# A change to a kernel

A Trainium2 kernel in raw Bass. Each change is traced through the code before it is run; then its result is given, and at the end why.

## The inputs

From the reference program:

~~~python
kernel_name = 'mk_recurrent_d1_jaxref_r8_23be85'
~~~

The reference program's inputs, by name, type and shape:

~~~text
L0_attn_hidden_states: float32 [2, 1024, 512]
L0_attn_w_qkv: float32 [1536, 512]
L0_attn_q_ln_w: float32 [512]
L0_attn_q_ln_b: float32 [512]
L0_attn_k_ln_w: float32 [512]
L0_attn_k_ln_b: float32 [512]
L0_attn_w_out: float32 [512, 512]
L0_ffn_lora_A: float32 [8, 16, 512]
L0_ffn_lora_B: float32 [8, 512, 16]
L0_ffn_W: float32 [512, 512]
L0_ffn_bias: float32 [512]
L0_ffn_lora_weights: float32 [8]
~~~

## The kernel

This version passes the check below. Parts that the changes do not touch are left out, as marked.

~~~python
from contextlib import ExitStack
import concourse.bass as bass
from concourse import mybir
F32 = mybir.dt.float32
F32R = mybir.dt.float32r
BF16 = mybir.dt.bfloat16
ALU = mybir.AluOpType
ACT = mybir.ActivationFunctionType
AX = mybir.AxisListType
P = 128
B, S, D = 2, 1024, 512
H = 32
HD = D // H
DC = D // P
TILES = B * S // P
GT = 4
GROUPS = TILES // GT
SB = S // P
# ... lines 19 to 22 left out
QH = 4
QUADS = B * H // QH
BUFS = 3
PARTS = 3
N_ALIBI = 4 * PARTS
HALF = 64
# ... lines 29 to 34 left out
CW = 512
MASKED = -1e30
TB = 4
assert K_EXP <= HALF
UNITS = [(1, kb) for kb in (0, 7, 1, 6, 2, 5, 3, 4)] + [(0, kb) for kb in (0, 3, 1, 2)]
NU, NU1 = 12, 8
NPROB = 4
LAG = 2
def unit_cols(u):
    c, kb = UNITS[u]
    q0 = max(CW * c, P * kb)
    return q0, CW * (c + 1) - q0
# ... lines 47 to 69 stand in the diff
        at = [sum(cols[:u]) + cols[u] * (j + 1) / 2 for j in range(2)]
        for a in at:
            upto = round(NRED * a / sum(cols))
            out.append(range(done, upto))
            done = upto
    return out
# ... lines 76 to 132 stand in the diff
        sb = lambda name, shape, dt: ctx.enter_context(nc.sbuf_tensor(name, shape, dt))
        scratch = {(t, part): nc.dram_tensor(f"{t}{part + 1}_scratch", [B, D, S], F32R, kind="Internal").ap()
                   for t in "qk" for part in range(2)}
        alibi_r = nc.dram_tensor("alibi_scratch", [2, H, N_ALIBI, S], F32R, kind="Internal").ap()
        psum = ctx.enter_context(nc.psum_tensor("psum", [P, 8, 512], F32))
        bank = [psum[:, i, :] for i in range(8)]
        v_all = sb("v_all", [P, QUADS, SB, QH * HD], F32)
        z_all = sb("z_all", [P, TILES, D], F32)
        ident = sb("ident", [P, P], F32)
        mask_q = [sb(f"mask_q{i}", [P, 2 * P], BF16) for i in range(2)]
        mask_k = [sb(f"mask_k{i}", [P, 2, 2 * P], BF16) for i in range(2)]
        qT0 = sb("qT0", [P, 2, S], F32R)
# ... lines 145 to 151 stand in the diff
        attn = v_all
        at = [turner.full[i][:, :, :].rearrange("p a t -> p (a t)") for i in range(2)]
        staged = sem("staged")
        av = attn[:, :, :, :].rearrange("p (b m) k f -> p b m k f", b=B)
        def stage(pool, n, i, t):
            pool.tensor_copy(at[t % 2].rearrange("p (m f) -> p m f", f=QH * HD),
                             av[:, bass.ds((i >> 1) % B, 1), :, bass.ds((i % 2) * TB + t, 1), :]
                             .rearrange("p a m k f -> p (a m k) f")).then_inc(staged, 1)
        qT = [qT0] + [sb(f"qT{i}", [P, 2, S], F32R) for i in range(1, BUFS)]
        kT = [kT0] + [sb(f"kT{i}", [P, 2, S], F32R) for i in range(1, BUFS)]
# ... lines 162 to 168 stand in the diff
    FULL0, LO0, STORE0 = 4, 2, 32
    def __init__(self, nc, sem, sb, qk_bank, ident, scratch):
        self.nc, self.qk_bank, self.ident, self.scratch = nc, qk_bank, ident, scratch
        self.qk = [sb(f"qk{i}", [P, 2, 2, D], F32) for i in range(2)]
        self.full = [sb(f"full{i}", [P, 2, 2 * P], F32) for i in range(2)]
        self.part = [[sb(f"part{x + 1}_{i}", [P, 2, 2 * P], F32R) for i in range(2)] for x in range(2)]
# ... lines 175 to 181 left out
    def tensor(self, pe, n, par, k, pair):
        pe.wait_ge(self.qk_norm, (n >> 2) * 2 + 2)
        pe.wait_ge(self.qk_full, 2 * n - 2 + self.FULL0)
        for x in range(2):
            c = 2 * (k % 2) + x
            for t in range(2):
                mm = pe.transpose(self.qk_bank[par][:, (2 * x + t) * P:(2 * x + t + 1) * P],
                                  self.qk[pair][:, k // 2, t, c * P:(c + 1) * P], self.ident[:, :])
        mm.then_inc(self.qk_turned, 1)
    def scalar(self, act, n, par, k, pair):
# ... lines 192 to 200 left out
        act.activation(self.part[0][par][:, :, :], self.full[par][:, :, :], ACT.Copy).then_inc(self.qk_hi, 1)
    def gpsimd(self, pool, n, par, k, pair):
        pool.wait_ge(self.qk_hi, n + 1)
        pool.tensor_tensor(self.part[1][par][:, :, :], self.full[par][:, :, :], self.part[0][par][:, :, :].bitcast(F32),
                           ALU.subtract).then_inc(self.qk_lo, 1)
    def sync(self, sp, n, par, k, pair):
        t, c0 = "qk"[k // 2], 2 * (k % 2)
        row, tok = (n >> 4) % B, (n >> 2) % 4
        for x, (ready, start) in enumerate(((self.qk_hi, 0), (self.qk_lo, self.LO0))):
            sp.wait_ge(ready, n + 1 + start)
            dst = self.scratch[t, x][bass.ds(row, 1), c0 * P:(c0 + 2) * P, bass.ds(tok * 2 * P, 2 * P)].bitcast(F32)
# ... lines 212 to 218 left out
class QuadLoads:
    SEM = 16 * 2 * 2 * (len(TERMS) + 1)
    def __init__(self, sem, scratch, alibi, alibi_r, ones, low):
        self.scratch, self.alibi, self.alibi_r, self.ones, self.low = scratch, alibi.bitcast(BF16), alibi_r, ones, low
        self.loaded = [sem(f"qk_loaded{i}") for i in range(BUFS)]
# ... lines 224 to 258 left out
def project_stage(nc, sem, bank, turner, quad_in, v_all, z_all, ident, mask_q, mask_k, qT0, kT0, ones,
                  x_in, w_qkv, q_w, q_b, k_w, k_b, lora_a, lora_b, ffn_w, ffn_bias, lora_w):
    WG = 4
    with ExitStack() as ctx:
        sb = lambda name, shape, dt: ctx.enter_context(nc.sbuf_tensor(name, shape, dt))
# ... lines 264 to 306 left out
        z_done = sem("z_done")
        qk_stat = sem("qk_stat")
        qk_sd = sem("qk_sd")
# ... lines 310 to 317 stand in the diff
        LORA, SMALL = 16 * (1 + DC + 1), 16 * 5
        PREP = len(prep_bank)
        vt = v_all[:, :, :, :].rearrange("p (b m) k f -> p b m k f", b=B)
# ... lines 321 to 325 left out
        def units(g, t, first, unit):
            if not (first and t < 2):
# ... lines 328 to 330 left out
        with nc.Block() as block:
            @block.sync
            def _(sp):
# ... lines 334 to 353 left out
                def body(g, first, last):
                    for t in range(GT):
# ... lines 356 to 359 left out
                        if last and t == 1:
                            turner.stored(sp, SB)
                            sp.wait_ge(quad_in.alibi_in, 16)
                            quad_in.load(sp, 0, 0, qT0, kT0)
                            sp.wait_ge(quad_in.ones_set, quad_in.ROWS_SET)
# ... lines 365 to 367 left out
            def _(pool):
# ... lines 369 to 502 left out
            def _(v):
# ... lines 504 to 523 left out
                def x_split(n, par):
                    v.wait_ge(x_hi, n + 1)
                    v.tensor_tensor(xT_lo[par][:, :, :], turn_bank[par][:, :].rearrange("p (c t) -> p c t", c=DC),
                                    xT_hi[par][:, :, :].bitcast(F32), ALU.subtract).then_inc(x_lo, 1)
                def weights_lo(g):
                    for n in range(g * DC, (g + 1) * DC):
                        v.wait_ge(w_hi_done, n + 1)
                        v.tensor_tensor(wt_lo[:, n % DC, g * D:(g + 1) * D], prep_bank[n % PREP][:, :],
                                        wt_hi[:, n % DC, g * D:(g + 1) * D].bitcast(F32), ALU.subtract).then_inc(w_lo_done, 1)
# ... lines 533 to 553 left out
                before = chained[0]
                def body(g, first, last):
                    for t in range(GT):
# ... lines 557 to 563 left out
                        for i, ready in ((0, q_out), (1, k_out)):
                            v.wait_ge(ready, n + 1)
                            v.tensor_scalar(pair[:, i, t % 2, :], out_bank[i], -CLIP, CLIP, ALU.max, ALU.min).then_inc(qk_clip, 1)
# ... lines 567 to 574 left out
                        dst = vt[:, bass.ds(half, 1), :, bass.ds((g % 2) * GT + t, 1), :].rearrange("p a m k f -> p (a m k) f")
                        v.tensor_scalar(dst, out_bank[2].rearrange("p (m f) -> p m f", f=QH * HD), -CLIP, CLIP,
# ... lines 577 to 581 left out
                        for i in range(2):
                            ins = v.tensor_scalar(pair[:, i, t % 2, :], pair[:, i, t % 2, :], mv[:, i, 0:1], rs[:, i:i + 1],
                                                  ALU.subtract, ALU.mult)
                        ins.then_inc(qk_norm, 1)
                        v.wait_ge(z_out, n + 1)
# ... lines 587 to 593 stand in the diff
        prob = [sb(f"prob{i}", [P, QH, CW], F32) for i in range(NPROB)]
        oT = [sb(f"oT{i}", [P, CW], F32) for i in range(2)]
        top = sb("top", [P, 2, 2, SB + 4], F32)
        mcol = [sb(f"mcol{i}", [P, 2, 2, 2, 4], F32R) for i in range(2)]
        mrow = [sb(f"mrow{i}", [32, P], F32) for i in range(2)]
# ... lines 599 to 607 stand in the diff
        red_out = [sem(f"red_out{g}") for g in range(2)]
        red_done = sem("red_done")
        m_chain = sem("m_chain")
        m_cols = [sem(f"m_cols{c}") for c in range(2)]
        m_in = [sem(f"m_in{c}") for c in range(2)]
        rows_out = sem("rows_out")
        exp_out = [sem(f"exp_out{g}") for g in range(2)]
        exp_done = sem("exp_done")
        unit_seen = sem("unit_seen")
        masked = sem("masked")
        pv_done = sem("pv_done")
        o_taken = sem("o_taken")
        inv_done = sem("inv_done")
        wo_in = sem("wo_loaded")
# ... lines 622 to 629 stand in the diff
                for s in range(BUFS):
# ... lines 631 to 646 stand in the diff
                def send_rows(s, c):
                    for g in range(2):
                        for p in range(2):
                            r = HALF * g + R_MAX
                            j = 16 * g + 8 * p
                            sp.dma_start(qT[s][r:r + 2, p, c * CW:(c + 1) * CW].bitcast(F32).rearrange("x (b t) -> x b t", t=P),
                                         mrow[c][j:j + 8, :]).then_inc(m_in[c], 16)
                for k in range(2):
                    turner.sync(sp, *turner.last_pair(k))
                for s in range(1, BUFS):
                    quad_in.load_rows(sp, qT[s], kT[s])
# ... lines 658 to 678 stand in the diff
            @block.gpsimd
            def _(pool):
                for c in range(2):
                    pool.sem_inc(m_in[c], ROWS0)
                for k in range(2):
                    turner.gpsimd(pool, *turner.last_pair(k))
                for i in range(BUFS):
                    pool.memset(vq[i][:, :, :, :], 1.0).then_inc(v_filled, 1)
                pool.wait_ge(v_filled, BUFS)
                def copy_v(n, s):
                    pool.tensor_copy(vq[s][:, :, :, 0:HD], v_all[:, bass.ds(n, 1), :, :]
                                     .rearrange("p a k (h d) -> p (a k) h d", h=QH)).then_inc(v_copied, 1)
                for k in range(2, turner.UP):
                    turner.gpsimd(pool, *turner.last_pair(k))
                def step(n, s, i, left):
                    if left >= 1:
                        if left < FIRST:
                            pool.wait_ge(pv_done, unit_number(n - 2, 0, NU1) + PV0)
# ... lines 697 to 765 stand in the diff
                        if len(dst.shape) == 3:
                            src = src.unsqueeze(1).broadcast_to([HALF, n, cols])
                        return pe.matmul(dst, mask_q[j][rows, P * g:P * (g + 1)], src, start=start, stop=stop)
                    several = diag and n > 1
                    if several:
                        for j in range(2):
# ... lines 772 to 806 stand in the diff
                    q0, w = unit_cols(u)
                    first, final = (0, NU1 - 1) if c else (NU1, NU - 1)
                    if u == first and not (left == FIRST):
                        pe.wait_ge(o_taken, 2 * n + 1 + (u == NU1))
# ... lines 811 to 869 stand in the diff
                        if here and u == NU1:
                            pe.wait_ge(m_in[0], (n + 2) * ROWS_SEM + ROWS0)
                        quad = s if u < NU1 else (s + 1) % BUFS
                        if here:
                            exponents(n, quad, left, u, 0)
                        slots(SPREAD[2 * u])
                        if u >= LAG and has_unit(left, u - LAG):
                            if u - LAG == NU1:
# ... lines 878 to 892 stand in the diff
                def maxima(slot, banks, pieces):
                    p, qb, kc = pieces[0]
# ... lines 895 to 901 stand in the diff
                            dst, src = top[:, g, :, e], src.rearrange("r (p w) -> r p w", p=2)
                        else:
                            dst, src = top[:, g, :, 0:SB + 1:SB], src.rearrange("r (p e w) -> r p e w", p=2, e=2)
                        v.tensor_reduce(dst, src, AX.X, ALU.max).then_inc(red_done, 1)
                def split(c, chain, slots):
                    v.wait_ge(red_done, 2 * slots)
                    if c == 1:
                        v.tensor_tensor(top[:, :, :, 4:8], top[:, :, :, 4:8], top[:, :, :, 8:12], ALU.max).then_inc(m_chain, 1)
                        chain += 1
                        v.wait_ge(m_chain, chain)
                    m = top[:, :, :, 4 * c:4 * c + 4]
                    hi, lo = (mcol[c][:, :, :, x, :] for x in range(2))
                    v.tensor_scalar(hi, m, -1.0, None, ALU.mult).then_inc(m_chain, 1)
                    v.wait_ge(m_chain, chain + 1)
                    v.scalar_tensor_tensor(out=lo, in0=m, scalar=-1.0, in1=hi.bitcast(F32), op0=ALU.mult, op1=ALU.subtract)\
                     .then_inc(m_cols[c], 1)
# ... lines 918 to 951 stand in the diff
        sb = lambda name, shape, dt: ctx.enter_context(nc.sbuf_tensor(name, shape, dt))
        aT_hi = [sb(f"aT_hi{i}", [P, DC, P], F32R) for i in range(2)]
        aT_lo = [sb(f"aT_lo{i}", [P, DC, P], F32R) for i in range(2)]
# ... lines 955 to 959 left out
        turn_bank, out_bank = [bank[0], bank[1]], [bank[2], bank[3]]
# ... lines 961 to 979 left out
        with nc.Block() as block:
            @block.sync
            def _(sp):
# ... lines 983 to 993 left out
            def _(pool):
# ... lines 995 to 1000 left out
            def _(act):
                def cut(n, t):
                    act.wait_ge(a_turned, n + 1 + A0)
                    act.activation(aT_hi[t % 2][:, :, :], turn_bank[t % 2][:, :].rearrange("p (c t) -> p c t", c=DC),
                                   ACT.Copy).then_inc(a_hi, 1)
# ... lines 1006 to 1064 left out
    rows = _np.empty((2, H, N_ALIBI, S), _np.float32)
    for h in range(H):
        left = _np.float32(slopes[h])
# ... lines 1068 to 1086 left out
    rows = alibi_rows()
# ... lines 1088 to 1093 left out
~~~

## The check

Each version is built for the chip and then run in the instruction-level simulator with its race detector on. The run must end, and the outputs must be finite and agree with the reference within bounds. A version can fail by a data race, a semaphore race, a deadlock, NaN or inf, wrong values, a read of memory that it has not written, or a refusal by the build. The simulator fills memory that was never written with NaN and refuses most reads of bytes that still belong to an earlier tile. The race detector takes semaphore waits and drains, with what follows from them, as order. Queue order serves between TensorE's matmuls and transposes, except in the row-tile case below; on another engine it does not order a compute instruction's write after an earlier compute instruction's read, whatever the distance. It also counts as data races, when nothing orders them, two engines on one PSUM bank and 32-partition quadrant, reads included; two matmuls from different row tiles of one tiling mode into one bank and quadrant; and two Pool instructions in which different Q7 cores both read or both write the same 16 partitions, the cores being counted from each operand's start partition. A wait on an engine's compute instruction covers its earlier compute instructions. Most reads of SBUF or PSUM bytes last written under another tensor's name are refused, padding included.

## Change 1, to the kernel above

~~~diff
--- before.py
+++ after.py
@@ -47,23 +47,31 @@
 def is_diag(u):
     c, kb = UNITS[u]
     return kb >= 4 * c
-def unit_slots(u):
+def unit_pairs(u):
     return 2 if unit_cols(u)[1] > CW // 2 else 1
 DIAG1 = sum(is_diag(u) for u in range(NU1))
 DIAG = sum(is_diag(u) for u in range(NU))
 def diag_before(u):
     return sum(is_diag(x) for x in range(u))
-MAX0 = [[(0, 0, 0), (0, 4, 1), (1, 0, 0), (1, 4, 1)], [(0, 1, 0), (1, 1, 0)],
-        [(0, 2, 0)], [(1, 2, 0)], [(0, 3, 0)], [(1, 3, 0)]]
-MAX1 = [[(0, 4, 0)], [(1, 4, 0)], [(0, 5, 0)], [(1, 5, 0)], [(0, 5, 1), (1, 5, 1)], [(0, 6, 0)], [(1, 6, 0)],
-        [(0, 6, 1)], [(1, 6, 1)], [(0, 7, 0)], [(1, 7, 0)], [(0, 7, 1)], [(1, 7, 1)]]
-N0, N1 = len(MAX0), len(MAX1)
-LEAD = 3
+MAX = [[(0, 0, 0), (0, 4, 1), (1, 0, 0), (1, 4, 1)], [(0, 1, 0), (1, 1, 0)],
+       [(0, 2, 0)], [(1, 2, 0)], [(0, 3, 0)], [(1, 3, 0)],
+       [(0, 4, 0)], [(1, 4, 0)], [(0, 5, 0)], [(1, 5, 0)], [(0, 5, 1), (1, 5, 1)], [(0, 6, 0)], [(1, 6, 0)],
+       [(0, 6, 1)], [(1, 6, 1)], [(0, 7, 0)], [(1, 7, 0)], [(0, 7, 1)], [(1, 7, 1)]]
+NMAX, END0, END1 = len(MAX), 5, len(MAX) - 1
 def piece_cols(qb, kc):
     return min(CW, P * (qb + 1) - CW * kc)
-R1, R0, TURN_R, NRED = N1 - LEAD, N1 - LEAD + N0, N1 + N0 - 1, N1 + N0 + 1
-HEAD_R = N0 + LEAD
-PRE_R = NRED - 1
+HEAD = 9
+TURN_R, NRED = 18, NMAX + 1
+FIRST, LAST = QUADS, 0
+def slot_at(r):
+    i = HEAD + r - (r > TURN_R)
+    return 1 + i // NMAX, i % NMAX
+def slot_of_end(end):
+    return next(r for r in range(NRED) if r != TURN_R and slot_at(r)[1] == end)
+def has_slot(left, r):
+    return r == TURN_R or slot_at(r)[0] <= left or left == LAST and r in WO_SLOTS
+def has_unit(left, u):
+    return left < FIRST if u < NU1 else left >= 1
 def spread():
     out, done, cols = [], 0, [unit_cols(u)[1] for u in range(NU)]
     for u in range(NU):
@@ -76,57 +84,71 @@
 SPREAD = spread()
 assert SPREAD[-1].stop == NRED
 def after_slot(r):
-    return next(u for u in range(NU + 1) if u and SPREAD[2 * u - 1].stop > r)
-U_ROWS1 = after_slot(R1 + 2)
-U_ROWS0 = min(NU - 1, after_slot(R0 + 2))
+    return min(NU - 1, next((u for u in range(1, NU) if SPREAD[2 * u - 1].stop > r), NU - 1))
+ROWS_U = [after_slot(slot_of_end(end) + 2) for end in (END0, END1)]
+ROWS_Q = [slot_at(slot_of_end(end))[0] for end in (END0, END1)]
+assert ROWS_U[0] != ROWS_U[1]
+HEAD_ROWS = int(HEAD > END0)
 U_TAKE1 = NU1 - 1 + LAG
 U_TAKE0 = LAG - 1
-FULL_E = sum(unit_slots(u) for u in range(NU)) + 2
-STEP1_E = sum(unit_slots(u) for u in range(NU1))
-STEP0_E = FULL_E - 2 - STEP1_E
-ERING, RRING = 2, 3
-FIRST, LAST = QUADS, 0
+WO_SLOTS = (0, 1)
+RING = 7
+def places():
+    exp_at, rows_at, red_at, owner, n_exp = {}, {}, {}, {}, 0
+    at = 0
+    for u in range(NU):
+        for c in range(2):
+            if ROWS_U[c] == u:
+                rows_at[c], owner[at] = at, ("exp", n_exp)
+                at, n_exp = at + 1, n_exp + 1
+        for j in range(2):
+            if j < unit_pairs(u):
+                exp_at[u, j] = at
+                for g in range(2):
+                    owner[at] = ("exp", n_exp)
+                    at, n_exp = at + 1, n_exp + 1
+            for r in SPREAD[2 * u + j]:
+                red_at[r] = at
+                for g in range(2):
+                    owner[at] = ("red", 2 * r + g)
+                    at += 1
+    return exp_at, rows_at, red_at, owner, n_exp
+EXP_AT, ROWS_AT, RED_AT, OWNER, FULL_E = places()
+PLACES = -(-len(OWNER) // RING) * RING
+FULL_X = FULL_E - 2
+def has_rows(left, c):
+    return ROWS_Q[c] <= left
+def has_place(left, at):
+    if at not in OWNER:
+        return False
+    kind, number = OWNER[at]
+    if kind == "red":
+        return has_slot(left, number // 2)
+    if at in ROWS_AT.values():
+        return has_rows(left, 0 if ROWS_AT[0] == at else 1)
+    return has_unit(left, max(u for (u, j), first in EXP_AT.items() if first <= at))
+def count(left, kind, at=PLACES):
+    return sum(OWNER[x][0] == kind for x in range(at) if has_place(left, x))
+def exp_base(n, left):
+    if left == FIRST:
+        return HEAD_ROWS
+    if left == LAST:
+        return HEAD_ROWS + count(FIRST, "exp") + (QUADS - 2) * FULL_E + count(1, "exp") + FULL_E - count(2, "exp")
+    return n * FULL_E + HEAD_ROWS + count(FIRST, "exp")
 def red_base(n, left):
     if left == FIRST:
-        return HEAD_R
+        return HEAD
     if left == LAST:
-        return HEAD_R + PRE_R + (QUADS - 2) * NRED + R1 + 1
-    return n * NRED + HEAD_R + PRE_R
-def has_slot(left, r):
-    if left == FIRST:
-        return r != TURN_R
-    return left >= 2 or r == TURN_R or (left == 1 and r < R1)
-def red_use(left, r):
-    return sum(has_slot(left, x) for x in range(r))
-def red_bank(n, s, left, r, g):
-    first = red_base(n, left) if left in (FIRST, LAST) else s * NRED + HEAD_R + PRE_R
-    return (2 * (first + red_use(left, r)) + g) % RRING
-assert FULL_E % ERING == 0
-def exp_base(n, left):
-    if left == FIRST:
-        return 1
-    if left == LAST:
-        return 1 + 2 + STEP0_E + (QUADS - 1) * FULL_E - 1
-    return n * FULL_E + 3 + STEP0_E
-def has_unit(left, u):
-    return left < FIRST if u < NU1 else left >= 1
-def exp_use(left, u):
-    rows = (left >= 1 and U_ROWS1 <= u) + (left >= 2 and U_ROWS0 <= u)
-    return rows + sum(unit_slots(x) for x in range(u) if has_unit(left, x))
-def exp_bank(n, left, use):
-    first = exp_base(n, left) if left in (FIRST, LAST) else 3 + STEP0_E
-    return (first + use) % ERING
-def half_base(n, left):
+        return HEAD + (QUADS - 1) * NRED + count(1, "red") // 2
+    return (n + 1) * NRED + HEAD
+def unit_base(n, left):
     if left == FIRST:
         return 0
-    return n * (FULL_E - 2) + STEP0_E
-def half_use(left, u):
-    return sum(unit_slots(x) for x in range(u) if has_unit(left, x))
-def rows1_use(left):
-    return exp_use(left, U_ROWS1) - 1 - (left >= 2 and U_ROWS0 <= U_ROWS1)
-def rows0_use(left):
-    return exp_use(left, U_ROWS0) - 1
-assert U_ROWS0 > U_ROWS1
+    return n * (FULL_X // 2) + sum(unit_pairs(u) for u in range(NU1, NU))
+def pairs_before(left, u):
+    return sum(unit_pairs(x) for x in range(u) if has_unit(left, x))
+assert count(BUFS, "exp") == FULL_E == count(2, "exp") and count(2, "red") == 2 * NRED
+assert all(has_place(FIRST, at) for at in range(PLACES - 2 * RING, PLACES) if at in OWNER)
 def build(nc, x_in, w_qkv, q_w, q_b, k_w, k_b, w_out, lora_a, lora_b, ffn_w, ffn_bias, lora_w, alibi, out):
     with ExitStack() as ctx:
         sem = lambda name: ctx.enter_context(nc.semaphore(name))
@@ -145,7 +167,7 @@
         kT0 = sb("kT0", [P, 2, S], F32R)
         ones = sb("ones", [2, P], F32)
         low = [sb(f"low_{t}", [1, S], F32) for t in "qk"]
-        turner = Turner(nc, sem, sb, [bank[2], bank[3]], ident, scratch)
+        turner = Turner(nc, sem, sb, [bank[6], bank[7]], ident, scratch)
         quad_in = QuadLoads(sem, scratch, alibi, alibi_r, ones, low)
         project_stage(nc, sem, bank, turner, quad_in, v_all, z_all, ident, mask_q, mask_k, qT0, kT0, ones,
                       x_in, w_qkv, q_w, q_b, k_w, k_b, lora_a, lora_b, ffn_w, ffn_bias, lora_w)
@@ -162,7 +184,7 @@
         assert (QUADS - 1) % BUFS == 0
         wo_hi = kT[1][:, :, :].rearrange("p a (b d) -> p (a b) d", d=D)
         wo_lo = qT[1][:, :, :].rearrange("p a (b d) -> p (a b) d", d=D)
-        attend_stage(nc, sem, psum, bank, turner, quad_in, qT, kT, v_all, ident, mask_q, mask_k, attn, w_out, wo_hi, wo_lo, stage)
+        attend_stage(nc, sem, bank, turner, quad_in, qT, kT, v_all, ident, mask_q, mask_k, attn, w_out, wo_hi, wo_lo, stage)
         combine_stage(nc, sem, bank, x_in, wo_hi, wo_lo, z_all, at, staged, stage, ident, out)
 class Turner:
     UP = 4
@@ -310,8 +332,8 @@
         waited = sem("waited")
         dve = sem("dve_chain")
         turn_bank = [bank[0], bank[1]]
-        out_bank = bank[4:8]
-        prep_bank = [bank[2], bank[3]] + out_bank
+        out_bank = bank[2:6]
+        prep_bank = [bank[6], bank[7]] + out_bank
         xr = x_in.rearrange("b (t p) d -> (b t) p d", p=P)
         w_src = [w_qkv[g * D:(g + 1) * D, :] for g in range(3)] + [ffn_w]
         UP = turner.UP
@@ -587,7 +609,7 @@
                         v.tensor_tensor(z_all[:, bass.ds(n, 1), :].rearrange("p a d -> p (a d)"), out_bank[3], bias_bc[:, :],
                                         ALU.add).then_inc(z_done, 1)
                 groups(v, body)
-def attend_stage(nc, sem, psum, bank, turner, quad_in, qT, kT, v_all, ident, mask_q, mask_k, attn, w_out, wo_hi, wo_lo, stage):
+def attend_stage(nc, sem, bank, turner, quad_in, qT, kT, v_all, ident, mask_q, mask_k, attn, w_out, wo_hi, wo_lo, stage):
     with ExitStack() as ctx:
         sb = lambda name, shape, dt: ctx.enter_context(nc.sbuf_tensor(name, shape, dt))
         vq = [sb(f"vq{i}", [P, SB, QH, 32], F32) for i in range(BUFS)]
@@ -599,9 +621,7 @@
         inv = sb("inv", [P, 2 * 4, QH], F32)
         warm = sb("warm", [P, 1], F32)
         wo_raw = turner.qk[0][:, :, :, :].rearrange("p a b d -> p (a b) d")
-        ering = [psum[:, 2 + 2 * i:4 + 2 * i, :] for i in range(ERING)]
-        rring = [bank[0], bank[1], bank[6]]
-        out_t = bank[7]
+        ring, out_t = bank[0:RING], bank[RING]
         loaded, LOADS = quad_in.loaded, quad_in.SEM
         v_filled = sem("v_filled")
         v_copied = sem("v_copied")
@@ -622,8 +642,8 @@
         wo_hi_done = sem("wo_hi_done")
         ROWS_SEM = 16 * 4
         ROWS0, PV0 = 64, 16
-        turn_after = {0: 0, 1: 1, 3: 2, 5: 3}
-        wo_after = {1: 0, 3: 1}
+        turn_after = {0: 0, 1: 1, 2: 2, 3: 3}
+        HRING = RING - 1
         def steps(eng, step):
             step(-1, BUFS - 1, -1, FIRST)
             with eng.Fori(0, QUADS // BUFS - 1) as i:
@@ -631,16 +651,12 @@
                     step(i * BUFS + s, s, i, BUFS)
             for n in range(QUADS - QUADS % BUFS - BUFS, QUADS):
                 step(n, n % BUFS, n // BUFS, QUADS - 1 - n)
-        def slot_pieces(r):
-            if r < R1:
-                return 1, MAX1[LEAD + r]
-            if r < R0:
-                return 2, MAX0[r - R1]
-            return 2, MAX1[r - R0 - (r > TURN_R)]
         def unit_number(n, left, u):
             return u - NU1 if left == FIRST else n * NU + (NU - NU1) + u
         def masked_number(n, left, u):
             return diag_before(u) - DIAG1 if left == FIRST else n * DIAG + (DIAG - DIAG1) + diag_before(u)
+        def exp_number(n, left, at):
+            return exp_base(n, left) + count(left, "exp", at)
         with nc.Block() as block:
             @block.sync
             def _(sp):
@@ -658,21 +674,20 @@
                 quad_in.load(sp, 1, 1, qT[1], kT[1])
                 for k in range(2, turner.UP):
                     turner.sync(sp, *turner.last_pair(k))
-                sp.wait_ge(exp_done, 1)
-                send_rows(0, 0)
+                if HEAD_ROWS:
+                    sp.wait_ge(exp_done, 1)
+                    send_rows(0, 0)
                 quad_in.load(sp, 2, 2, qT[2], kT[2])
                 turner.stored(sp, TILES)
                 sp.dma_start(wo_raw[:, :, :], w_out.rearrange("(t p) d -> p t d", p=P)).then_inc(wo_in, 16)
                 def step(n, s, i, left):
-                    if left >= 1:
-                        sp.wait_ge(exp_done, exp_base(n, left) + rows1_use(left) + 1)
-                        send_rows((s + 1) % BUFS, 1)
+                    for c in sorted(range(2), key=lambda c: ROWS_U[c]):
+                        if has_rows(left, c):
+                            sp.wait_ge(exp_done, exp_number(n, left, ROWS_AT[c]) + 1)
+                            send_rows((s + ROWS_Q[c]) % BUFS, c)
                     if BUFS <= left < FIRST:
-                        sp.wait_ge(exp_done, exp_base(n, left) + exp_use(left, NU1 - 1) + unit_slots(NU1 - 1))
+                        sp.wait_ge(exp_done, exp_number(n, left, EXP_AT[NU1 - 1, unit_pairs(NU1 - 1) - 1]) + 2)
                         quad_in.load(sp, n + BUFS, s, qT[s], kT[s])
-                    if left >= 2:
-                        sp.wait_ge(exp_done, exp_base(n, left) + rows0_use(left) + 1)
-                        send_rows((s + 2) % BUFS, 0)
                 steps(sp, step)
                 sp.wait_ge(m_in[0], ROWS_SEM * QUADS + ROWS0)
                 sp.wait_ge(m_in[1], ROWS_SEM * QUADS + ROWS0)
@@ -697,69 +712,87 @@
                         copy_v(n + 1, (s + 1) % BUFS)
                     for u in range(NU):
                         if has_unit(left, u) and is_diag(u):
-                            pool.wait_ge(exp_done, exp_base(n, left) + exp_use(left, u) + unit_slots(u))
+                            pool.wait_ge(exp_done, exp_number(n, left, EXP_AT[u, unit_pairs(u) - 1]) + 2)
                             pool.sem_inc(unit_seen, 1)
                             pool.affine_select(out=prob[u % NPROB][:, :, 0:P], in_=prob[u % NPROB][:, :, 0:P], compare_op=ALU.is_ge,
                                                fill=0.0, base=0, pattern=[[0, QH], [1, P]], channel_multiplier=-1).then_inc(masked, 1)
                     if left == LAST:
-                        pool.wait_ge(red_done, 2 * (red_base(n, left) + 3))
+                        pool.wait_ge(red_done, 2 * red_base(n, left) + count(left, "red"))
                         stage(pool, 0, 0, 0)
                 steps(pool, step)
             @block.scalar
             def _(act):
-                def copy_rows(c, number, slot):
+                def copy_rows(c, number, src):
                     act.wait_ge(rows_out, number + 1)
-                    act.activation(mrow[c][:, :], slot[0:32, 0, 0:P], ACT.Copy).then_inc(exp_done, 1)
+                    act.activation(mrow[c][:, :], src[0:32, 0:P], ACT.Copy).then_inc(exp_done, 1)
                 for k in range(turner.UP):
                     turner.scalar(act, *turner.last_pair(k))
                 act.activation(warm[:, :], ident[:, 0:1], ACT.Exp)
-                copy_rows(0, 0, ering[0])
+                if HEAD_ROWS:
+                    copy_rows(0, 0, ring[2 * HEAD % HRING])
                 def take_output(n, left, u, c):
                     act.wait_ge(pv_done, unit_number(n, left, u) + 1 + PV0)
                     act.activation(oT[c][:, :], out_t[:, :], ACT.Copy).then_inc(o_taken, 1)
                 def step(n, s, i, left):
                     for u in range(NU):
-                        if u == U_ROWS1 and left >= 1:
-                            act.wait_ge(m_in[1], (n + 1) * ROWS_SEM + ROWS0)
-                            copy_rows(1, 2 * n + 3, ering[exp_bank(n, left, rows1_use(left))])
-                        if u == U_ROWS0 and left >= 2:
-                            act.wait_ge(m_in[0], (n + 2) * ROWS_SEM + ROWS0)
-                            copy_rows(0, 2 * n + 4, ering[exp_bank(n, left, rows0_use(left))])
+                        for c in range(2):
+                            if u == ROWS_U[c] and has_rows(left, c):
+                                act.wait_ge(m_in[c], (n + ROWS_Q[c]) * ROWS_SEM + ROWS0)
+                                copy_rows(c, 2 * n + 2 + HEAD_ROWS + (ROWS_U[c] > ROWS_U[1 - c]), ring[ROWS_AT[c] % RING])
                         if has_unit(left, u):
-                            w, ns, use = unit_cols(u)[1], unit_slots(u), exp_use(left, u)
-                            for j in range(ns):
-                                src = ering[exp_bank(n, left, use + j)]
+                            w, np = unit_cols(u)[1], unit_pairs(u)
+                            act.wait_ge(pv_done, unit_number(n, left, u) - NPROB + 1 + PV0)
+                            for j in range(np):
                                 for g in range(2):
-                                    act.wait_ge(exp_out[g], half_base(n, left) + half_use(left, u) + j + 1)
-                                if j == 0:
-                                    act.wait_ge(pv_done, unit_number(n, left, u) - NPROB + 1 + PV0)
-                                if ns == 2:
-                                    act.activation(prob[u % NPROB][:, 2 * j:2 * j + 2, 0:w], src[:, :, 0:w], ACT.Exp).then_inc(exp_done, 1)
-                                else:
-                                    act.activation(prob[u % NPROB][:, :, 0:w].rearrange("r (p g) w -> r p g w", p=2),
-                                                   src[:, :, 0:2 * w].rearrange("r g (p w) -> r p g w", p=2), ACT.Exp).then_inc(exp_done, 1)
+                                    src = ring[(EXP_AT[u, j] + g) % RING]
+                                    act.wait_ge(exp_out[g], unit_base(n, left) + pairs_before(left, u) + j + 1)
+                                    if np == 2:
+                                        act.activation(prob[u % NPROB][:, 2 * j + g, 0:w], src[:, 0:w], ACT.Exp).then_inc(exp_done, 1)
+                                    else:
+                                        act.activation(prob[u % NPROB][:, g:QH:2, 0:w], src[:, 0:2 * w].rearrange("r (p w) -> r p w", p=2),
+                                                       ACT.Exp).then_inc(exp_done, 1)
                         if u == U_TAKE0 and left < FIRST:
                             take_output(n, left, -1, 0)
-                        if u == U_TAKE1 and 1 <= left < FIRST:
+                        if u == U_TAKE1 and left < FIRST:
                             take_output(n, left, NU1 - 1, 1)
-                        if left == LAST and u in wo_after:
-                            use = wo_after[u]
-                            for x in range(2):
-                                act.wait_ge(red_out[x], red_base(n, left) + use + 1)
-                                act.activation(wo_hi[:, 2 * use + x, :], rring[(2 * (red_base(n, left) + use) + x) % RRING], ACT.Copy)\
-                                   .then_inc(wo_hi_done, 1)
-                    if left == LAST:
-                        take_output(n, left, NU1 - 1, 1)
+                        if left == LAST and u == 1:
+                            for r in WO_SLOTS:
+                                for x in range(2):
+                                    act.wait_ge(red_out[x], red_base(n, left) + r + 1)
+                                    act.activation(wo_hi[:, 2 * r + x, :], ring[(RED_AT[r] + x) % RING], ACT.Copy).then_inc(wo_hi_done, 1)
                 steps(act, step)
             @block.tensor
             def _(pe):
                 pe.sem_inc(pv_done, PV0)
-                def maxima_slot(s, slot, banks, pieces):
+                def bank_free(n, left, at):
+                    back, of = at - RING, left
+                    while True:
+                        if back < 0:
+                            if of == FIRST:
+                                break
+                            back, of = back + PLACES, of if of == BUFS else of + 1
+                        elif has_place(of, back):
+                            break
+                        else:
+                            back -= RING
+                    before = n if of == left and back < at else n - 1
+                    if of == FIRST and back < 0:
+                        uses = [x for x in range(2 * HEAD + HEAD_ROWS) if x % HRING == at % RING]
+                        if at % RING < HRING and uses:
+                            if uses[-1] == 2 * HEAD:
+                                pe.wait_ge(exp_done, 1)
+                            else:
+                                pe.wait_ge(red_done, uses[-1] + 1)
+                        return
+                    assert before is n or left == BUFS or of == left + 1
+                    kind, _ = OWNER[back]
+                    if kind == "exp":
+                        pe.wait_ge(exp_done, exp_base(before, of) + count(of, "exp", back) + 1)
+                    else:
+                        pe.wait_ge(red_done, 2 * red_base(before, of) + count(of, "red", back) + 1)
+                def maxima_slot(s, pieces, banks, free):
                     qb, kc = pieces[0][1:]
                     w, n, diag = piece_cols(qb, kc), len(pieces), kc == qb // 4
-                    def free(g):
-                        if not (isinstance(slot, int) and 2 * slot + g < RRING):
-                            pe.wait_ge(red_done, 2 * slot + g - RRING + 1)
                     def mask(j, g, dst, cols, start, stop):
                         rows = slice(HALF * g, HALF * (g + 1))
                         src = mask_k[j][rows, g, 2 * P - cols:2 * P]
@@ -772,35 +805,34 @@
                             for g in range(2):
                                 if j == 0:
                                     free(g)
-                                mask(j, g, rring[banks[g]][:, 0:n * w].rearrange("r (n w) -> r n w", n=n), w, j == 0, False)
+                                mask(j, g, banks[g][:, 0:n * w].rearrange("r (n w) -> r n w", n=n), w, j == 0, False)
                     for x, (p, qb, kc) in enumerate(pieces):
                         for g in range(2):
                             rows = slice(HALF * g, HALF * g + K_MAX)
                             if not several:
                                 free(g)
-                            mm = pe.matmul(rring[banks[g]][:, x * w:(x + 1) * w], qT[s][rows, p, qb * P:(qb + 1) * P],
+                            mm = pe.matmul(banks[g][:, x * w:(x + 1) * w], qT[s][rows, p, qb * P:(qb + 1) * P],
                                            kT[s][rows, p, kc * CW:kc * CW + w], start=not several, stop=not diag or several and x == n - 1)
                             if x == n - 1 and (several or not diag):
                                 mm.then_inc(red_out[g], 1)
                     if diag and not several:
                         for j in range(2):
                             for g in range(2):
-                                mm = mask(j, g, rring[banks[g]][:, w - P:w], P, False, j == 1)
+                                mm = mask(j, g, banks[g][:, w - P:w], P, False, j == 1)
                                 if j == 1:
                                     mm.then_inc(red_out[g], 1)
                 def exponents(n, s, left, u, j):
                     c, kb = UNITS[u]
                     q0, w = unit_cols(u)
-                    ns, use = unit_slots(u), exp_use(left, u) + j
-                    dst = ering[exp_bank(n, left, use)]
-                    if not (left == FIRST and exp_base(n, left) + use < ERING):
-                        pe.wait_ge(exp_done, exp_base(n, left) + use - ERING + 1)
-                    for k, p in enumerate([j] if ns == 2 else range(2)):
+                    np, at = unit_pairs(u), EXP_AT[u, j]
+                    for k, p in enumerate([j] if np == 2 else range(2)):
                         for g in range(2):
+                            if k == 0:
+                                bank_free(n, left, at + g)
                             rows = slice(HALF * g, HALF * g + K_EXP)
-                            mm = pe.matmul(dst[:, g, k * w:(k + 1) * w], kT[s][rows, p, kb * P:(kb + 1) * P],
+                            mm = pe.matmul(ring[(at + g) % RING][:, k * w:(k + 1) * w], kT[s][rows, p, kb * P:(kb + 1) * P],
                                            qT[s][rows, p, q0:q0 + w], start=True, stop=True)
-                            if p == 1 or ns == 2:
+                            if p == 1 or np == 2:
                                 mm.then_inc(exp_out[g], 1)
                 def apply_v(n, s, left, u):
                     c, kb = UNITS[u]
@@ -811,59 +843,66 @@
                     if is_diag(u):
                         pe.wait_ge(masked, masked_number(n, left, u) + 1)
                     else:
-                        pe.wait_ge(exp_done, exp_base(n, left) + exp_use(left, u) + unit_slots(u))
+                        pe.wait_ge(exp_done, exp_number(n, left, EXP_AT[u, unit_pairs(u) - 1]) + 2)
                     for h in range(QH):
                         mm = pe.matmul(out_t[32 * h:32 * h + 32, q0 - CW * c:q0 - CW * c + w], vq[s][:, kb, h, :],
                                        prob[u % NPROB][:, h, 0:w], start=(u == first), stop=(u == final))
                     mm.then_inc(pv_done, 1)
-                def turn_rows(c, q, use, slot):
+                def turn_rows(c, q, dst):
                     pe.wait_ge(m_cols[c], q + 1)
-                    if use is not None:
-                        pe.wait_ge(exp_done, use - ERING + 1)
-                    pe.transpose(slot[0:32, 0, 0:P], mcol[c][:, :, :, :, :].bitcast(F32).rearrange("p g a x b -> p (g a x b)"),
+                    pe.transpose(dst[0:32, 0:P], mcol[c][:, :, :, :, :].bitcast(F32).rearrange("p g a x b -> p (g a x b)"),
                                  ident[:, :]).then_inc(rows_out, 1)
-                def turn_output(n, slot, banks):
+                def turn_output(n, left):
                     for c in range(2):
-                        pe.wait_ge(red_done, 2 * slot + c - RRING + 1)
+                        at = RED_AT[TURN_R] + c
+                        bank_free(n, left, at)
+                        if left == FIRST:
+                            pe.transpose(ring[at % RING][:, 0:P], ident[:, :], ident[:, :]).then_inc(red_out[c], 1)
+                            continue
                         pe.wait_ge(o_taken, 2 * n + 1 + c)
                         for b in range(4):
-                            mm = pe.transpose(rring[banks[c]][:, b * P:(b + 1) * P], oT[c][:, b * P:(b + 1) * P], ident[:, :])
+                            mm = pe.transpose(ring[at % RING][:, b * P:(b + 1) * P], oT[c][:, b * P:(b + 1) * P], ident[:, :])
                         mm.then_inc(red_out[c], 1)
-                def turn_out_weights(slot, number):
+                def turn_out_weights(n, left, r):
                     pe.wait_ge(wo_in, 16)
                     for x in range(2):
-                        pe.wait_ge(red_done, 2 * slot + x - RRING + 1)
-                        dc = 2 * number + x
+                        at = RED_AT[r] + x
+                        bank_free(n, left, at)
+                        dc = 2 * r + x
                         for t in range(4):
-                            mm = pe.transpose(rring[(2 * slot + x) % RRING][:, t * P:(t + 1) * P], wo_raw[:, t, dc * P:(dc + 1) * P], ident[:, :])
+                            mm = pe.transpose(ring[at % RING][:, t * P:(t + 1) * P], wo_raw[:, t, dc * P:(dc + 1) * P], ident[:, :])
                         mm.then_inc(red_out[x], 1)
                 pe.wait_ge(loaded[0], LOADS)
-                for r in range(HEAD_R):
-                    maxima_slot(0, r, [(2 * r + g) % RRING for g in range(2)], (MAX0 + MAX1)[r])
+                for r in range(HEAD):
+                    def head_free(g):
+                        if 2 * r + g >= HRING:
+                            pe.wait_ge(red_done, 2 * r + g - HRING + 1)
+                    maxima_slot(0, MAX[r], [ring[(2 * r + g) % HRING] for g in range(2)], head_free)
                     if r in turn_after:
                         turner.tensor(pe, *turner.last_pair(turn_after[r]))
+                if HEAD_ROWS:
+                    pe.wait_ge(red_done, 2 * HEAD - HRING + 1)
+                    turn_rows(0, 0, ring[2 * HEAD % HRING])
                 pe.wait_ge(turner.qk_full, turner.UP * TILES + turner.FULL0)
-                turn_rows(0, 0, None, ering[0])
                 pe.wait_ge(quad_in.ones_in, quad_in.ROWS_IN * BUFS)
                 def step(n, s, i, left):
                     def slots(which):
                         for r in which:
-                            slot = red_base(n, left) + red_use(left, r)
-                            banks = [red_bank(n, s, left, r, g) for g in range(2)]
-                            if r == TURN_R and 1 <= left < FIRST:
-                                turn_output(n, slot, banks)
-                            elif r != TURN_R and has_slot(left, r):
-                                quad, pieces = slot_pieces(r)
-                                if r == R1:
-                                    pe.wait_ge(loaded[(s + 2) % BUFS], (i + 1 + (s + 2) // BUFS) * LOADS)
-                                maxima_slot((s + quad) % BUFS, slot, banks, pieces)
+                            if r == TURN_R:
+                                turn_output(n, left)
+                            elif left == LAST and r in WO_SLOTS:
+                                turn_out_weights(n, left, r)
+                            elif has_slot(left, r):
+                                quad, k = slot_at(r)
+                                if k == 0:
+                                    pe.wait_ge(loaded[(s + quad) % BUFS], (i + 1 + (s + quad) // BUFS) * LOADS)
+                                maxima_slot((s + quad) % BUFS, MAX[k], [ring[(RED_AT[r] + g) % RING] for g in range(2)],
+                                            lambda g: bank_free(n, left, RED_AT[r] + g))
                     for u in range(NU):
-                        if u == U_ROWS1 and left >= 1:
-                            use = rows1_use(left)
-                            turn_rows(1, n + 1, exp_base(n, left) + use if left < FIRST else None, ering[exp_bank(n, left, use)])
-                        if u == U_ROWS0 and left >= 2:
-                            use = rows0_use(left)
-                            turn_rows(0, n + 2, exp_base(n, left) + use, ering[exp_bank(n, left, use)])
+                        for c in range(2):
+                            if u == ROWS_U[c] and has_rows(left, c):
+                                bank_free(n, left, ROWS_AT[c])
+                                turn_rows(c, n + ROWS_Q[c], ring[ROWS_AT[c] % RING])
                         here = has_unit(left, u)
                         if here and u == 0:
                             pe.wait_ge(m_in[1], (n + 1) * ROWS_SEM + ROWS0)
@@ -878,15 +917,10 @@
                                 pe.wait_ge(v_copied, n + 2)
                             apply_v(n, s if u - LAG < NU1 else (s + 1) % BUFS, left, u - LAG)
                         if u < LAG and left < FIRST:
-                            apply_v(n - 1, s, left + 1, NU + u - LAG)
-                        if here and unit_slots(u) == 2:
+                            apply_v(n - 1, s, left + 1 if left != BUFS else left, NU + u - LAG)
+                        if here and unit_pairs(u) == 2:
                             exponents(n, quad, left, u, 1)
                         slots(SPREAD[2 * u + 1])
-                        if left == LAST and u in wo_after:
-                            turn_out_weights(red_base(n, left) + wo_after[u], wo_after[u])
-                    if left == LAST:
-                        slot = red_base(n, left) + 2
-                        turn_output(n, slot, [(2 * slot + c) % RRING for c in range(2)])
                 steps(pe, step)
             @block.vector
             def _(v):
@@ -895,7 +929,7 @@
                     w, n, e = piece_cols(qb, kc), len(pieces), SB * kc + qb - 4 * kc
                     for g in range(2):
                         v.wait_ge(red_out[g], slot + 1)
-                        src = rring[banks[g]][:, 0:n * w]
+                        src = banks[g][:, 0:n * w]
                         if n == 1:
                             dst = top[:, g, p, e:e + 1]
                         elif n == 2:
@@ -918,34 +952,41 @@
                 def normalise(n, slot, banks):
                     for c in range(2):
                         v.wait_ge(red_out[c], slot + 1)
-                        o = rring[banks[c]].rearrange("p (b h x) -> p b h x", b=4, h=QH)
+                        o = banks[c].rearrange("p (b h x) -> p b h x", b=4, h=QH)
                         v.reciprocal(inv[:, 4 * c:4 * c + 4, :], o[:, :, :, HD]).then_inc(inv_done, 1)
                         v.wait_ge(inv_done, 2 * n + c + 1)
                         dst = attn[:, bass.ds(n, 1), 4 * c:4 * c + 4, :].rearrange("p a b (h d) -> p (a b) h d", h=QH)
                         v.tensor_tensor(dst, o[:, :, :, 0:HD], inv[:, 4 * c:4 * c + 4, :].unsqueeze(3).broadcast_to([P, 4, QH, HD]),
                                         ALU.mult).then_inc(red_done, 1)
-                for r in range(HEAD_R):
-                    maxima(r, [(2 * r + g) % RRING for g in range(2)], (MAX0 + MAX1)[r])
-                    if r == N0 - 1:
-                        split(0, 0, N0)
+                def reduce(slot, banks, quad, k):
+                    maxima(slot, banks, MAX[k])
+                    if k == END0:
+                        split(0, 3 * quad, slot + 1)
+                    if k == END1:
+                        split(1, 3 * quad + 1, slot + 1)
+                for r in range(HEAD):
+                    reduce(r, [ring[(2 * r + g) % HRING] for g in range(2)], 0, r)
                 def step(n, s, i, left):
                     for r in range(NRED):
-                        slot, banks = red_base(n, left) + red_use(left, r), [red_bank(n, s, left, r, g) for g in range(2)]
-                        if r == TURN_R and 1 <= left < FIRST:
-                            normalise(n, slot, banks)
-                        elif r != TURN_R and has_slot(left, r):
-                            maxima(slot, banks, slot_pieces(r)[1])
-                            if r == R1 - 1:
-                                split(1, 3 * n + 4, slot + 1)
-                            if r == R0 - 1:
-                                split(0, 3 * n + 6, slot + 1)
-                    if left == LAST:
-                        slot = red_base(n, left)
-                        for dc in range(4):
-                            v.wait_ge(wo_hi_done, dc + 1)
-                            v.tensor_tensor(wo_lo[:, dc, :], rring[(2 * slot + dc) % RRING], wo_hi[:, dc, :].bitcast(F32),
-                                            ALU.subtract).then_inc(red_done, 1)
-                        normalise(n, slot + 2, [(2 * slot + 4 + c) % RRING for c in range(2)])
+                        if not has_slot(left, r):
+                            continue
+                        slot = red_base(n, left) + count(left, "red", RED_AT[r]) // 2
+                        banks = [ring[(RED_AT[r] + g) % RING] for g in range(2)]
+                        if r == TURN_R:
+                            if left == FIRST:
+                                for c in range(2):
+                                    v.wait_ge(red_out[c], slot + 1)
+                                    v.memset(inv[:, 4 * c:4 * c + 4, :], 0.0).then_inc(red_done, 1)
+                            else:
+                                normalise(n, slot, banks)
+                        elif left == LAST:
+                            for x in range(2):
+                                dc = 2 * r + x
+                                v.wait_ge(wo_hi_done, dc + 1)
+                                v.tensor_tensor(wo_lo[:, dc, :], banks[x], wo_hi[:, dc, :].bitcast(F32), ALU.subtract).then_inc(red_done, 1)
+                        else:
+                            quad, k = slot_at(r)
+                            reduce(slot, banks, n + quad, k)
                 steps(v, step)
 def combine_stage(nc, sem, bank, x_in, wo_hi, wo_lo, z_all, at, staged, stage, ident, out):
     with ExitStack() as ctx:
~~~

### Trace

1. Hunks in order.
 - Tables: MAX0/MAX1 merge into MAX. The constants and helpers here include HEAD=9, TURN_R=18, NRED, `slot_at`, `has_slot` and `has_unit`.
 - `places()`: one numbering for exponents, rows and maxima. RING=7 replaces ERING/RRING, and the base functions are new.
 - Turner banks move to 6,7; project `out_bank` moves to 2..5 and `prep_bank` follows.
 - `attend_stage` drops `psum`; ring is banks 0..6 and out_t is bank 7.
 - sp: order of row sends and loads, and their `exp_done` numbers.
 - pool: `exp_done` numbers, and the final `red_done`.
 - act: one activation per g, a new expression for the row-copy number, and both output-weight slots after u == 1.
 - pe: `bank_free`, a dummy transpose in FIRST, output weights in slots 0 and 1.
 - v: `reduce`, a memset of `inv` in FIRST, output weights in slots.

2. Constants. Unit widths are 512,128,512,256,512,384,512,512 | 512,128,384,256, sum 4608. Pairs are 2,1,2,1,2,2,2,2 | 2,1,2,1 = 20. NMAX = 19 and NRED = 20. SPREAD by round(20a/4608): [0],[1] for u0; [],[2] for u1; [3],[4] for u2; [5],[] for u3; [6],[7]; [8],[9]; [10],[11]; [12],[13]; [14,15],[16] for u8; [],[]; [17],[18] for u10; [],[19]. END0 falls at r=15 (quad n+2) and END1 at r=9 (quad n+1), so ROWS_U = [11, 7], ROWS_Q = [2, 1] and HEAD_ROWS = 1. FULL_E = 42. OWNER has 82 entries, so PLACES = 84.

3. Does `red_base` match? The head gives 9 slots and n=-1 starts at 9. For n=0 the base is 29 = 9+20. Steps -1..13 are full, giving 309 at n=14. There `left`=1 keeps r=0..9 and 18, which is 11 slots, so LAST starts at 320. The formula gives 9+15*20+11 = 320. Closed. The pool's last wait adds 6, the three slots of LAST times two.

4. Do the exponent counts match? `unit_base` is n*20+6, and FIRST holds units 8..11 with 6 pairs. `exp_base(-1, BUFS)` gives count(FIRST)-41, so places counted from the end of the FIRST step come out the same. At n=0 the walk can reach 75..81, all present in FIRST. Closed.

5. Rows. copy_rows numbers are 0 (head), then 2n+3 for c=1 and 2n+4 for c=0: 1,2 at n=-1 and 3,4 at n=0, ending at 31 for n=14, c=1. The mrow guard for c=1 waits n+1 sends and for c=0 n+2, which is 0 and 1 at n=-1. Each m_in ends at 16 sends. Unit 8 of step n needs n+2 sends for c=0: the head plus steps -1..n-1. Closed.

6. Head banks. Maxima use 0..5 modulo 6, the turner 6 and 7. The head row transpose uses 18%6 = 0 after `red_done` ≥ 13, that is, after use 12 of bank 0. In the FIRST step bank 0 waits `exp_done` ≥ 1 and banks 1..5 wait their last head maximum. Bank 6 follows the `qk_full` wait: 64+4 is two increments for each of 32 turned tiles plus the base. Closed.

7. Vector state. `split` chains run 0→1, 1→3, 3→4, with quads strictly in sequence. `top` columns 4:8 are rewritten from r=16 of a step. The rows of the previous maxima are transposed at u=7, before r=12, and `red_out` carries that order to VectorE. `inv` is memset at r=18 of n=-1. Its next write waits on transposes issued after `bank_free` waits on `red_done` beyond the memset. Closed.

8. Exponent layout. For two pairs, head 2j+g receives bank g; for one pair, `g:QH:2` takes p=0,1. Widths are at most 256 there, so 2w fits one bank. The two row tiles write adjacent ring banks, never the same one. Closed.

9. A middle step: does the shared ring close a cycle? Exponent places are freed by ScalarE in place order and maxima places by VectorE. Neither depends on a later place. take_output at u=9 needs unit 7, applied at PE u=9, and PE needs `o_taken` only at u=10. No cycle.

10. The LAST step, n=15, left=0. Places by `places()`: u0 has exp(0,0) at 0,1; r=0 at 2,3; exp(0,1) at 4,5; r=1 at 6,7. u1 has one pair at 8,9. `has_slot(LAST, 0)` is true through `r in WO_SLOTS`, so place 2 (bank 2) holds output-weight transpose dc=0. Who frees bank 2 for place 9?

11. PE at u=1 runs `exponents(n, quad, left, 1, 0)`. For k=0, g=1 it calls `bank_free(15, 0, 9)`: back = 2, `has_place(0, 2)` true, kind "red". It waits `red_done` ≥ 2*320 + 0 + 1 = 641. By step 3 exactly 640 increments precede it. Only VectorE's `wo_lo` subtraction for dc=0 supplies number 641.

12. That subtraction is behind `v.wait_ge(wo_hi_done, dc + 1)`, which is 1. `wo_hi_done` comes from the ACT copies inside `if left == LAST and u == 1:`. That block stands after the unit's exponent block in the same iteration. Before reaching it, ACT must pass `act.wait_ge(exp_out[g], unit_base + pairs_before + j + 1)` for u=1, g=1. The increment on `exp_out[1]` is on the p=1 matmul of that very unit, issued after the `bank_free` of step 11.

13. Could something let ACT go first? ACT executes in order; u=0 has no weight copy, and take_output at u=1 also sits behind the exponents. PE executes its waits in order, so the p=1 matmul cannot pass. The cycle is PE(place 9) → VectorE(wo_lo 0) → ScalarE(wo_hi 0) → ScalarE(exp u1 g1) → PE(place 9). It does not depend on timing. Place 8 is harmless: its predecessor is place 1, an exponent.

14. Remaining places in LAST: the final TURN at u=10 waits `o_taken` 31 and 32, and take 32 comes at ACT u=9, so that part would close. SBUF allocations do not grow.

15. Weighing: bases, rows, head banks and hazards all close. The one fault is the certain cycle in the last step, where the output-weight copies sit one unit too late for a ring of seven. The forecast is that the kernel stops there, at build or in the simulator.

Verdict before the run: it deadlocks (chance of passing: 4 in 100).

### Result

The version deadlocked.

~~~text
DeadlockException: Deadlock detected!
simulate(): machine quiescent with 46 timeline(s) still parked — deadlock:
  core 0 I-3241: parked on SemWait { wait: SyncWait { sync_type: semaphore, id: 163, ant_name: Some("exp_done"), wait_mode: sem_ge_imm, wait_value: Some(650), wait_reg: None }, receive_overhead_ns: 8 }
  core 0 I-4196: parked on SemWait { wait: SyncWait { sync_type: semaphore, id: 161, ant_name: Some("exp_out0"), wait_mode: sem_ge_imm, wait_value: Some(309), wait_reg: None }, receive_overhead_ns: 8 }
  core 0 I-6958: parked on SemWait { wait: SyncWait { sync_type: semaphore, id: 154, ant_name: Some("red_done"), wait_mode: sem_ge_imm, wait_value: Some(641), wait_reg: None }, receive_overhead_ns: 29 }
[cut]
~~~

## Trying a fix

Steps 11 to 13 found it: TensorE parks on `red_done` 641 for place 9, ScalarE on `exp_out0` 309 (g=0; step 12 named g=1), Pool on `exp_done` 650 for unit 1. The list is cut. The copies must precede unit 1's exponents; moving them keeps the seven-bank ring.

~~~diff
--- before.py
+++ after.py
@@ -756,5 +756,5 @@
                         if u == U_TAKE1 and left < FIRST:
                             take_output(n, left, NU1 - 1, 1)
-                        if left == LAST and u == 1:
+                        if left == LAST and u == 0:
                             for r in WO_SLOTS:
                                 for x in range(2):
~~~

TensorE issues both weight slots during u=0; places 2, 3, 6 and 7 follow uses of step 14 or place 0, so ScalarE's copies can finish right after unit 0. VectorE then supplies `red_done` 641 and 642 for places 9 and 10. No count changes, and `kT[1]` was last read in step 13, before the awaited `red_out`. The risk is a race or wrong value that the deadlock hid; the recounted bases make a pass likely. Chance of passing: 83 in 100.

The patched version passed the check.

The pass confirms that moving the copies cures the deadlock and that no second fault was hidden, in the simulator and not on a chip. The ring and all counts stay; the cost is that ScalarE's unit 1 now also waits for slot 1. "The copies must precede unit 1's exponents" is too wide: only the dc=0 copy must. The sentence before the run that gives `red_done` 642 to place 10 is false. Place 10 belongs to maxima slot 2, which the last step does not have. There place 3 (bank 3, dc=1) is next followed by place 17, which waits for 642; place 6 (bank 6, dc=2) by place 13, which waits for 643; and place 7 (bank 0, dc=3) by place 21, which waits for 644. Places 13 and 17 belong to unit 2 and place 21 to unit 3.

## Why change 1 failed

The rule comes from the code: once exponents and maxima share one ring, no engine may put its read of a place behind work that needs that place's bank again. Before the change, `exponents` waited only on `exp_done`, and the weights used the separate `rring`.

A chip would likely hang too (not run): the Trainium skill's page on debugging hangs names unsatisfiable semaphore waits as a cause, and its PSUM page gives ScalarE's queue as strict FIFO.

The trace in hindsight. Steps 10 to 13 decided it. Step 12 follows `exp_out[1]` at g=1; that wait is real, but ScalarE parks one earlier, at g=0, for want of the same p=1 matmuls.

Step 6's "two increments for each of 32 turned tiles" rests partly on left-out Turner lines. The recounts of `SPREAD`, bases and places hold. The deadlock alone did not settle the data hazards; the pass of the patched version does so for the simulator's check. The trace named no second fault, and none showed.

To carry over. When separate PSUM rings are merged into one, list every place in ring order and check that each engine issues its reads before any work that needs the same bank again, including special uses in the last step. A copy placed after a later unit's work can close a cycle through the bank's next user.
